# A change to a kernel

A Trainium2 kernel in Tile. Each change is traced through the code before it is run; then its result is given, and at the end why.

## The inputs

The reference program's inputs, by name, type and shape:

~~~text
x: float32 [64, 32, 256]
itok_B_1_198: int32 [64]
itok_B_0_7: int32 [64]
itok_B_0_6: int32 [64]
itok_B_0_15: int32 [64]
L0_cond_weights: float32 [200, 32, 32]
L0_attn_Wq: float32 [2048, 256]
L0_attn_Wk: float32 [2048, 256]
L0_attn_Wv: float32 [2048, 256]
L0_attn_Wg: float32 [2048, 256]
L0_attn_Wo: float32 [256, 2048]
L0_attn_Ws1: float32 [16, 256]
L0_attn_Ws2: float32 [1024, 16]
L0_attn_bs2: float32 [1024]
L0_attn_g_norm_weight: float32 [128]
L0_cond2_Wg: float32 [256, 1024]
L0_cond2_Wu: float32 [256, 1024]
L0_cond2_Wd: float32 [1024, 256]
L0_cond2_Ag: float32 [8, 256, 16]
L0_cond2_Bg: float32 [8, 16, 1024]
L0_cond2_Au: float32 [8, 256, 16]
L0_cond2_Bu: float32 [8, 16, 1024]
L0_cond2_Ad: float32 [8, 1024, 16]
L0_cond2_Bd: float32 [8, 16, 256]
L0_ffn_w1: float32 [682, 256]
L0_ffn_w3: float32 [682, 256]
L0_ffn_w2: float32 [256, 682]
L1_cond_W: float32 [256, 256]
L1_cond_A: float32 [8, 16, 256]
L1_cond_Bm: float32 [8, 256, 16]
L1_cond_scalings: float32 [8]
L1_attn_W_qkv: float32 [256, 768]
L1_attn_b_qkv: float32 [768]
L1_attn_W_dense: float32 [256, 256]
L1_attn_b_dense: float32 [256]
L1_cond2_W: float32 [16, 256, 256]
L1_cond2_b: float32 [16, 256]
L1_ffn_w_gate_up: float32 [1408, 256]
L1_ffn_w_down: float32 [256, 704]
~~~

## The kernel

This version passes the check below. Parts that the changes do not touch are left out, as marked.

~~~python
from contextlib import ExitStack
import numpy as np
import concourse.bass as bass
import concourse.tile as tile
from concourse import mybir
from concourse._compat import with_exitstack
F32 = mybir.dt.float32
I32 = mybir.dt.int32
AF = mybir.ActivationFunctionType
ALU = mybir.AluOpType
AX = mybir.AxisListType
P = 128
B = 64
T = 32
D = 256
# ... lines 16 to 27 left out
def _constants():
# ... lines 29 to 34 left out
    same = p[:, None] // T == p[None, :] // T
    tri = (same & (p[:, None] <= p[None, :])).astype(f)
    put("ident", np.eye(P))
# ... lines 38 to 52 left out
    put("adapter", p // 16)
# ... lines 54 to 59 left out
def mk_kernel(
    ctx: ExitStack,
    tc: tile.TileContext,
    x_in, consts, idxs, condw, wqT, wkT, wvT, wgT, woT, ws1T, ws2T, gnw,
    cg, cu, cd, ag, bg, au, bu, ad, bd,
    f1T, f3T, f2T,
    lwT, laT, lb, lscal,
# ... lines 67 to 69 left out
):
    nc = tc.nc
    MULT, ADD, SUB, MAX, MIN = ALU.mult, ALU.add, ALU.subtract, ALU.max, ALU.min
    ctx.enter_context(tc.manual_schedule())
    keep = ctx.enter_context(tc.tile_pool(name="keep", bufs=1))
    psum = ctx.enter_context(tc.tile_pool(name="psum", bufs=8, space=bass.MemoryType.PSUM))
    def bank():
        return psum.tile([P, 512], F32, tag="ps", name="ps")
# ... lines 78 to 84 left out
    ident = const("ident")
    xq = [keep.tile([P, 2, D], F32, tag=f"x{q}", name=f"x{q}") for q in range(8)]
    def load_x(first, last):
        for q in range(first, last):
            nc.sync.dma_start(
                out=xq[q], in_=x_in[q * 256 : (q + 1) * 256, :].rearrange("(g p) f -> p g f", p=P)
            )
    load_x(0, 2)
    xg = [xq[g // 2][:, g % 2, :] for g in range(NG)]
    itf = keep.tile([P, 224], F32, tag="itf", name="itf")
    def idx(name, of=itf):
        lo, hi = _IDX[name]
        return of[:, lo:hi]
    cidx = keep.tile([P, NG], I32, tag="cidx", name="cidx")
    nc.vector.tensor_copy(idx("cond_tok"), idx("cond_tok", it))
    nc.vector.tensor_scalar(cidx, idx("cond_tok"), 32.0, const("p_mod32"), MULT, ADD)
# ... lines 101 to 105 left out
    m7 = keep.tile([P, B], F32, tag="m7", name="m7")
    m6 = keep.tile([P, B], F32, tag="m6", name="m6")
    def small_tables():
        rest = slice(_IDX["lora"][0], 224)
        nc.vector.tensor_copy(itf[:, rest], it[:, rest])
        nc.vector.tensor_scalar(eidx, idx("expert"), 128.0, const("p"), MULT, ADD)
        nc.vector.tensor_scalar(m7, idx("lora"), const("adapter"), None, ALU.is_equal)
        nc.vector.tensor_scalar(m6, idx("lora2"), const("adapter"), scal, ALU.is_equal, MULT)
    slots = ctx.enter_context(tc.tile_pool(name="slots", bufs=10))
    def slot(name, shape):
        return slots.tile(shape, F32, tag="slot", name=name)
    kept = ctx.enter_context(tc.tile_pool(name="kept", bufs=1))
    f1 = kept.tile([P, 2, 768], F32, tag="f1", name="f1")
    f3 = kept.tile([P, 2, 768], F32, tag="f3", name="f3")
    f2w = kept.tile([P, 6, D], F32, tag="f2w", name="f2w")
    f13 = kept.tile([P, 2, P], F32, tag="f13", name="f13")
    guT = kept.tile([P, 2, 1408], F32, tag="guT", name="guT")
    dnT = kept.tile([P, 6, D], F32, tag="dnT", name="dnT")
    def largest(s, r, v):
        nc.vector.tensor_reduce(s, v, AX.X, MAX, apply_absolute_value=True)
        nc.vector.tensor_scalar(s, s, 1.0 / 127.0, 1e-8, MULT, MAX)
        nc.vector.reciprocal(r, s)
    def rounded(v, s, r):
        nc.vector.tensor_scalar(v, v, r, ROUND, MULT, ADD)
        nc.vector.tensor_scalar(v, v, ROUND, 127.0, SUB, MIN)
        nc.vector.tensor_scalar(v, v, -127.0, s, MAX, MULT)
    def prepare(pool):
        for t, src in ((f1, f1T), (f3, f3T), (f2w, f2T)):
            nc.scalar.dma_start(out=t, in_=src.rearrange("(c p) f -> p c f", p=P))
        nc.gpsimd.memset(dnT[:64, 5, :], 0.0)
        rows = [(wgu[k * P : (k + 1) * P, :], D) for k in range(11)]
        rows += [(wdown[k * P : (k + 1) * P, :], 704) for k in range(2)]
        tiles = {}
# ... lines 139 to 145 stand in the diff
            flat = t.rearrange("p c f -> p (c f)")
            part = pool.tile([P, 1], F32, tag="part", name="part")
            yield
            nc.vector.tensor_reduce(part, flat, AX.X, ADD, apply_absolute_value=True)
            yield
            ps = bank()
            nc.tensor.matmul(ps[:, :1], lhsT=ones, rhs=part, start=True, stop=True)
            s = pool.tile([P, 1], F32, tag="tsc", name="tsc")
            nc.vector.tensor_scalar(s, ps[:, :1], 1.0 / (682 * 256), None, MULT)
            r = pool.tile([P, 1], F32, tag="trc", name="trc")
            nc.vector.reciprocal(r, s)
            for lo in (0, 768):
                v = flat[:, lo : lo + 768]
                yield
                nc.vector.tensor_scalar(v, v, r, ROUND, MULT, ADD)
                nc.vector.tensor_scalar(v, v, ROUND, 1.0, SUB, MIN)
                yield
                nc.vector.tensor_scalar(v, v, -1.0, s, MAX, MULT)
        for i, t in enumerate((f1, f3)):
            nc.gpsimd.tensor_copy(f13[:, :, i * 64 : (i + 1) * 64], t[:, :, 640:704])
        load_row(0)
        load_row(1)
        for k, (_, n) in enumerate(rows):
# ... lines 169 to 171 left out
            yield
            largest(s, r, t)
            rounded(t, s, r)
            yield
            if k < 11:
                ps = bank()
                for c in range(2):
                    nc.tensor.transpose(ps[:, c * P : (c + 1) * P], t[:, c * P : (c + 1) * P], ident)
                nc.scalar.copy(
                    guT[:, :, k * P : (k + 1) * P], ps[:, :D].rearrange("p (c f) -> p c f", c=2)
                )
            else:
                cols = slice((k - 11) * P, (k - 10) * P)
                ps, p5 = bank(), bank()
                for c in range(4):
                    nc.tensor.transpose(ps[:, c * P : (c + 1) * P], t[:, c * P : (c + 1) * P], ident)
                nc.tensor.transpose(p5[:, :P], t[:, 512:640], ident)
                nc.tensor.transpose(p5[:, P : 2 * P], t[:, 576:704], ident)
# ... lines 190 to 196 stand in the diff
        preparing = prepare(s1.enter_context(tc.tile_pool(name="rows", bufs=2)))
        weights = {}
        def load_weights(hq, names=("wq", "wk", "wv", "wg", "wo")):
            got = weights.setdefault(hq, [])
            for name, src in (("wq", wqT), ("wk", wkT), ("wv", wvT), ("wg", wgT)):
                if name not in names:
                    continue
                t = slot(name, [P, 2, 512])
                cols = slice(hq * 512, (hq + 1) * 512)
                if name in ("wv", "wg"):
                    nc.sync.dma_start(out=t, in_=src[:, cols].rearrange("(c p) f -> p c f", p=P))
                else:
                    for c in range(2):
                        halves = src[c * P : (c + 1) * P, cols].rearrange(
                            "p (h half r) -> p half h r", h=4, half=2
                        )
                        for half in range(2):
                            nc.sync.dma_start(
                                out=t[:, c, half * 256 : (half + 1) * 256].rearrange(
                                    "p (h r) -> p h r", h=4
                                ),
                                in_=halves[:, half, :, :],
                            )
                got.append(t)
            if "wo" in names:
                t = slot("wo", [P, 4, D])
# ... lines 223 to 225 left out
                got.append(t)
        def scale_wo(hq):
            t = weights[hq][4]
            nc.vector.tensor_scalar(t, t, gnwt, None, MULT)
# ... lines 230 to 252 left out
        def condition(q):
            banks = [bank(), bank()]
            for gi in range(4):
                g = q * 4 + gi
                w4 = work.tile([P, 4, T], F32, tag="w4", name="w4")
                nc.vector.tensor_tensor(
                    w4,
                    cwt[:, g, :].unsqueeze(1).to_broadcast([P, 4, T]),
                    const("blk4").unsqueeze(2).to_broadcast([P, 4, T]),
                    MULT,
# ... lines 263 to 270 left out
            for c in range(2):
                nc.scalar.copy(hsT[q][:, c, :], banks[c])
        rT = [p1.tile([P, 512], F32, tag=f"rT{q}", name=f"rT{q}") for q in range(2)]
        def low_rank(q):
            half = slice(q % 2 * 64, q % 2 * 64 + 64)
            ps = bank()
# ... lines 277 to 281 left out
            nc.scalar.activation(rT[q // 2][half, :], ps[half, :], AF.Identity, bias=const("row16")[half, :])
# ... lines 283 to 290 left out
        cosb = const("cos").unsqueeze(1).to_broadcast([P, 16, T])
        sinb = const("sin").unsqueeze(1).to_broadcast([P, 16, T])
        steps = [(hq, q) for hq in range(4) for q in range(8)]
        state = [{} for _ in steps]
        def at(i):
            hq, q = steps[i]
            return hq, q, weights[hq], hsT[q // 2], (q % 2) * 256, state[i]
        def project_qk(i, which, pr):
            hq, q, w, hs, lo, s = at(i)
            wt = w[0 if which == "q" else 1]
            ps = bank()
            for half in range(2):
                for c in range(2):
                    nc.tensor.matmul(
                        ps[:, half * 256 : (half + 1) * 256],
                        lhsT=wt[:, c, half * 256 + pr * P : half * 256 + (pr + 1) * P],
# ... lines 307 to 312 left out
            nc.vector.tensor_tensor(by_t(a.rearrange("p h t -> p (h t)")), by_t(ps), cosb, MULT)
            nc.vector.tensor_tensor(by_t(b.rearrange("p h t -> p (h t)")), by_t(ps), sinb, MULT)
            t = work.tile([P, 2, 256], F32, tag=f"{which}T", name=f"{which}T", bufs=2)
            nc.gpsimd.tensor_tensor(t[:, 0, :], a[:, 0, :], b[:, 1, :], SUB)
            nc.gpsimd.tensor_tensor(t[:, 1, :], a[:, 1, :], b[:, 0, :], ADD)
            s[which, pr] = t
        def by_parity(ap):
            return ap.rearrange("p (r e d) -> p r e d", r=2, e=2)
        def project_vg(i, which):
            hq, q, w, hs, lo, s = at(i)
            wt = w[2 if which == "v" else 3]
            for gi in range(2):
                ps = bank()
                for c in range(2):
                    nc.tensor.matmul(
# ... lines 328 to 334 stand in the diff
                    to, of = by_parity(t), by_parity(ps)
                    nc.scalar.activation(to[:, :, 0, :], of[:, :, 0, :], AF.Silu)
                    for half in range(2):
                        here, there = slice(half * 64, half * 64 + 64), slice(64 - half * 64, P - half * 64)
                        nc.scalar.activation(to[here, :, 1, :], of[there, :, 1, :], AF.Silu)
                s[which, gi] = t
        E32 = float(np.exp(np.float32(32.0)))
        def slots_exp(i):
            hq, q, w, hs, lo, s = at(i)
            r, low = rT[q // 4], q // 2 % 2 * 64
            es = work.tile([P, 4, 256], F32, tag="es", name="es")
            banks = [bank(), bank()]
            for major in range(2):
                for i in range(2):
                    rows = slice(low + 32 * i, low + 32 * i + 17)
# ... lines 350 to 362 left out
        def quarters(product):
            for e in range(2):
                for at in range(2):
                    out = at ^ e
                    product(e, slice(64 * at, 64 * at + 64), slice(64 * out, 64 * out + 64))
        def cumsum(i):
            s = state[i]
            banks = [bank(), bank()]
# ... lines 371 to 382 left out
        def scores(i):
            s = state[i]
            banks = [bank(), bank()]
            for gi in range(2):
                for pr in range(2):
                    k = gi * 2 + pr
                    for half in range(2):
                        for e in range(2):
                            r = slice(64 * e, 64 * e + 64)
                            for bp in range(2):
                                tok = slice(gi * P + bp * 64, gi * P + bp * 64 + 64)
                                nc.tensor.matmul(
                                    banks[e][64 * bp : 64 * bp + 64, k * 64 : (k + 1) * 64],
                                    lhsT=s["k", pr][r, half, tok], rhs=s["q", pr][r, half, tok],
                                    start=(half == 0), stop=(half == 1),
                                )
            aT = work.tile([P, 2, 4, 64], F32, tag="aT", name="aT", bufs=1)
            for e in range(2):
                nc.vector.tensor_tensor(
                    aT[:, e, :, :], banks[e][:, :256].rearrange("p (k t) -> p k t", k=4),
                    const("pair_scaled").unsqueeze(1).to_broadcast([P, 4, 64]), MULT,
                )
            s["aT"] = aT
        def attend(i):
            s = state[i]
            banks = [bank(), bank()]
# ... lines 409 to 417 left out
            ok = work.tile([P, 8, 64], F32, tag="ok", name="ok", bufs=1)
            for e in range(2):
                nc.vector.tensor_tensor(
                    ok[:, e * 4 : (e + 1) * 4, :].rearrange("p k m -> p (k m)"), banks[e][:, :256],
                    s["enz"][:, e, :], MULT,
# ... lines 423 to 425 left out
            qv = work.tile([P, 8, 64], F32, tag="qv", name="qv", bufs=1)
# ... lines 427 to 433 left out
        def weigh(i):
            s = state[i]
            qe = work.tile([P, 512], F32, tag="qe", name="qe", bufs=1)
            nc.gpsimd.tensor_tensor(
                qe.rearrange("p (k e m) -> p e k m", k=4, e=2),
                s["qv"].rearrange("p (e k) m -> p e k m", e=2),
                s["enz"].rearrange("p e (k m) -> p e k m", k=4), MULT,
            )
            e2 = work.tile([P, 8], F32, tag="e2", name="e2")
            nc.vector.scalar_tensor_tensor(e2, s["rs"], 1e-5, s["rs"], MULT, MULT)
            s["qe"], s["e2"] = qe, e2
        def turn_qe(i):
            s = state[i]
            ps = bank()
            for k in range(4):
                nc.tensor.transpose(
                    ps[:, k * P : (k + 1) * P], s["qe"][:, k * P : (k + 1) * P], ident
                )
            t = work.tile([P, 4, P], F32, tag="qeT", name="qeT", bufs=1)
            nc.scalar.copy(t.rearrange("p k t -> p (k t)"), ps)
            s["qeT"] = t
        def mix(i):
            s = state[i]
            banks = [bank(), bank()]
            for k in range(4):
                gi, pr = k // 2, k % 2
                for odd in range(2):
                    r = slice(odd * 64, odd * 64 + 64)
                    for bp in range(2):
                        t = slice(bp * 64, bp * 64 + 64)
# ... lines 464 to 469 left out
            w2T = work.tile([P, 2, 4, 64], F32, tag="w2T", name="w2T", bufs=1)
            for odd in range(2):
                nc.vector.tensor_tensor(
                    w2T[:, odd, :, :], banks[odd][:, :256].rearrange("p (k t) -> p k t", k=4),
                    const("pair").unsqueeze(1).to_broadcast([P, 4, 64]), MULT,
                )
            s["w2T"] = w2T
        def values(i):
# ... lines 478 to 480 left out
            po = [bank(), bank()]
# ... lines 482 to 491 left out
            for e in range(2):
                for k in range(4):
                    sq = work.tile([P, P], F32, tag="sq", name="sq", bufs=1)
# ... lines 495 to 498 left out
        def norm(i):
            s = state[i]
            nc.vector.scalar_tensor_tensor(s["f"], s["f"], 1.0 / P, s["e2"], MULT, ADD)
# ... lines 502 to 504 left out
        def gate(i):
# ... lines 506 to 509 left out
            for e in range(2):
                for k in range(4):
                    gi, h = k // 2, k % 2 * 2 + e
                    nc.vector.scalar_tensor_tensor(
                        s["og", gi][:, h, :], s["po"][e][:, k * P : (k + 1) * P],
                        f2[:, e * 4 + k : e * 4 + k + 1], s["g", gi][:, h * P : (h + 1) * P], MULT, MULT,
                    )
        def turn_og(i):
            s = state[i]
            for gi in range(2):
                ps = bank()
                for h in range(4):
                    nc.tensor.transpose(ps[:, h * P : (h + 1) * P], s["og", gi][:, h, :], ident)
                t = work.tile([P, 4, P], F32, tag="ogT", name="ogT")
                to = t.rearrange("p (r e) t -> p r e t", e=2)
                of = ps.rearrange("p (r e t) -> p r e t", r=2, e=2)
                nc.scalar.copy(to[:, :, 0, :], of[:, :, 0, :])
                for half in range(2):
                    here, there = slice(half * 64, half * 64 + 64), slice(64 - half * 64, P - half * 64)
                    nc.scalar.copy(to[:, :, 1, here], of[:, :, 1, there])
                s["ogT", gi] = t
        def leave(i):
            hq, q, w, hs, lo, s = at(i)
            ps = bank()
            for gi in range(2):
                for h in range(4):
                    nc.tensor.matmul(
                        ps[:, gi * D : (gi + 1) * D], lhsT=s["ogT", gi][:, h, :], rhs=w[4][:, h, :],
                        start=(h == 0), stop=(h == 3),
                    )
            xf = xq[q].rearrange("p g f -> p (g f)")
            nc.vector.tensor_tensor(xf, ps, xf, ADD)
            s.clear()
        def turn(n):
# ... lines 544 to 566 stand in the diff
            on(n, project_vg, "g")
            if n < 2:
                low_rank(n + 2)
            if n < 1:
                gather(n + 3)
            if n == 1:
                small_tables()
# ... lines 574 to 582 stand in the diff
                scale_wo(n // 8)
        for _ in preparing:
            pass
# ... lines 586 to 624 stand in the diff
    dw = load_w("dw", [P, 2, D], wdense.rearrange("(c p) f -> p c f", p=P))
# ... lines 626 to 766 stand in the diff
        for gi in range(2):
            for o in range(2):
                ps = bank()
                for k in range(2):
                    nc.tensor.matmul(
                        ps[:, :384], lhsT=c["eT"][:, k, gi * P : (gi + 1) * P],
                        rhs=qkvw[:, k, o * 384 : (o + 1) * 384], start=(k == 0), stop=(k == 1),
                    )
                def part(ap, lo, n):
                    return ap.rearrange("p (h s d) -> p s h d", s=3, d=16)[:, lo : lo + n, :, :]
                bias = qkvb[:, o * 384 : (o + 1) * 384]
                nc.vector.tensor_tensor(
                    qk[:, gi, :, o * 8 : (o + 1) * 8, :], part(ps[:, :384], 0, 2), part(bias, 0, 2), ADD
                )
                for e in range(2):
                    def of_head(ap):
                        return part(ap, 2, 1)[:, 0, :, :].rearrange("p (i e) d -> p i e d", e=2)[:, :, e, :]
                    nc.vector.tensor_tensor(
                        vb[:, gi, o * 4 : (o + 1) * 4, e, e * 16 : (e + 1) * 16],
                        of_head(ps[:, :384]), of_head(bias), ADD,
                    )
        ra = work.tile([P, 64, 4], F32, tag="ra4", name="ra4", bufs=1)
        rb = work.tile([P, 64, 4], F32, tag="rb4", name="rb4", bufs=1)
        v = qk.rearrange("p g s h d -> p (g s h) d")
        def freq(name, lo, n):
            return const(name)[:, lo : lo + n].unsqueeze(1).to_broadcast([P, 64, n])
        nc.vector.tensor_tensor(ra, v[:, :, 0:4], freq("cos4", 0, 4), MULT)
        nc.vector.tensor_tensor(rb[:, :, 0:2], v[:, :, 2:4], freq("sin4", 0, 2), MULT)
        nc.vector.tensor_tensor(rb[:, :, 2:4], v[:, :, 0:2], freq("sin4", 2, 2), MULT)
        nc.vector.tensor_tensor(v[:, :, 0:4], ra, rb, ADD)
        c["qk"] = qk
    def turn_qk(ch):
        c = chunks[ch]
        pq, pk = bank(), bank()
        flat = c["qk"].rearrange("p g s h d -> p g s (h d)")
        for which, ps in ((0, pq), (1, pk)):
            for gi in range(2):
                for o in range(2):
                    k = gi * 2 + o
                    nc.tensor.transpose(
                        ps[:, k * P : (k + 1) * P], flat[:, gi, which, o * P : (o + 1) * P], ident
                    )
        qT = work.tile([P, 4, P], F32, tag="qT2", name="qT2", bufs=1)
        nc.scalar.mul(qT.rearrange("p k t -> p (k t)"), pq, 0.25)
        kb = work.tile([P, 16, 2, T], F32, tag="kb", name="kb", bufs=1)
        nc.vector.tensor_tensor(
            kb, by_batch(pk).unsqueeze(2).to_broadcast([P, 16, 2, T]),
            const("head2").unsqueeze(1).unsqueeze(3).to_broadcast([P, 16, 2, T]), MULT,
        )
        c["qT"], c["kb"] = qT, kb
    def attn_scores(ch, k):
        c = chunks[ch]
        if k == 0:
            c["banks"] = [bank() for _ in range(4)]
        banks = c["banks"]
        for b in range(4):
            for i in range(4):
                r = slice(32 * i, 32 * i + 32)
# ... lines 825 to 832 left out
        s = work.tile([P, 2, 16, T], F32, tag="sc", name="sc", bufs=1)
        of_tile = s.rearrange("p g (o i e) j -> p (g o) i e j", o=2, i=4)
        for i in range(4):
            nc.vector.tensor_tensor(
                of_tile[:, :, i, :, :], banks[i][:, :256].rearrange("p (k e j) -> p k e j", k=4, e=2),
                const("causal").unsqueeze(1).unsqueeze(1).to_broadcast([P, 4, 2, T]), ADD,
# ... lines 839 to 842 left out
        nc.vector.tensor_tensor(flat, flat, mx.unsqueeze(2).to_broadcast([P, 32, T]), SUB)
        c["s"] = flat
    def attn_exp(ch):
        c = chunks[ch]
        flat = c["s"].rearrange("p h j -> p (h j)")
        nc.scalar.activation(flat, flat, AF.Exp)
    def attn_weights(ch):
        c = chunks[ch]
        rs = work.tile([P, 32], F32, tag="rs2", name="rs2")
        nc.vector.tensor_reduce(rs, c["s"], AX.X, ADD)
        nc.vector.reciprocal(rs, rs)
        nc.vector.tensor_tensor(c["s"], c["s"], rs.unsqueeze(2).to_broadcast([P, 32, T]), MULT)
        pT = work.tile([P, 32, T], F32, tag="pT", name="pT", bufs=1)
        nc.vector.transpose(pT.rearrange("p h t -> p (h t)"), c["s"].rearrange("p h j -> p (h j)"))
        c["pT"] = pT
    def attn_values(ch, k):
        c = chunks[ch]
        if k == 0:
            c["banks"] = [bank() for _ in range(4)]
        banks = c["banks"]
        gi, o = k // 2, k % 2
        for e in range(2):
            for i in range(4):
                for b in range(4):
                    r = slice(32 * b, 32 * b + 32)
# ... lines 868 to 874 left out
        aoT = work.tile([P, 4, 4, T], F32, tag="aoT", name="aoT", bufs=1)
        for b in range(4):
            nc.scalar.copy(aoT[:, :, b, :], banks[b][:, :P].rearrange("p (k t) -> p k t", k=4))
        c["aoT"] = aoT
    def attn_out(ch):
        c = chunks[ch]
        ps = bank()
        for gi in range(2):
# ... lines 883 to 889 left out
        nc.vector.tensor_tensor(x, ps, x, ADD)
    experts = {}
    def fetch(ch, b):
        got = experts.setdefault(ch, {})
        if b < 8:
            at, table = eidx[:, ch * 8 + b : ch * 8 + b + 1], ew
            t = work.tile([P, 2, D], F32, tag="we", name="we", bufs=8)
            to = t.rearrange("p c f -> p (c f)")
            got[b] = t
        else:
            at, table = idx("expert_tok", it)[:, ch * 2 + b - 8 : ch * 2 + b - 7], eb
            if b == 8:
                got[8] = work.tile([P, 2, D], F32, tag="eb", name="eb", bufs=1)
            to = got[8][:, b - 8, :]
        row = work.tile([P, 1], I32, tag="at", name="at", bufs=10)
        nc.vector.tensor_copy(row, at)
        nc.gpsimd.indirect_dma_start(
            out=to, out_offset=None, in_=table, in_offset=bass.IndirectOffsetOnAxis(ap=row, axis=0)
        )
    def experts_in(ch):
        c = chunks[ch]
        c["x3T"] = turned(
            lambda gi, k: xq[ch][:, gi, :].rearrange("p (i two) -> p two i", two=2)[:, k, :], "x3T", work, 1
        )
    def run_experts(ch, groups=(0, 1)):
        c = chunks[ch]
        got = experts[ch]
        bias = got[8]
        ps = bank()
        for gi in groups:
            for k in range(2):
                for b in range(4):
                    nc.tensor.matmul(
                        ps[b * T : (b + 1) * T, gi * D : (gi + 1) * D],
# ... lines 924 to 926 left out
        if groups[0] == 0:
            c["y"] = work.tile([P, 2, D], F32, tag="y", name="y", bufs=1)
            c["y3T"] = work.tile([P, 2, 256], F32, tag="y3T", name="y3T", bufs=1)
        g = slice(groups[0], groups[-1] + 1)
        y = c["y"]
        nc.vector.tensor_tensor(y[:, g, :], two(ps)[:, g, :], bias[:, g, :], ADD)
        n = len(groups)
        s = work.tile([P, 2], F32, tag="ys", name="ys")
        r = work.tile([P, 2], F32, tag="yr", name="yr")
        largest(s[:, :n], r[:, :n], y[:, g, :] if n > 1 else y[:, groups[0], :])
        for i, gi in enumerate(groups):
            rounded(y[:, gi, :], s[:, i : i + 1], r[:, i : i + 1])
    def turn_y(ch, groups=(0, 1)):
        c = chunks[ch]
        turned(lambda gi, k: c["y"][:, gi, k * P : (k + 1) * P], "", None, None, groups, c["y3T"])
    def quant_up(ch, gi):
        c = chunks[ch]
        h = work.tile([P, 704], F32, tag="h", name="h")
        for n in range(2):
            pair = []
            for lo in (n * 352, 704 + n * 352):
                ps = bank()
# ... lines 949 to 953 left out
                pair.append(ps)
            sg = work.tile([P, 352], F32, tag="sg2", name="sg2")
            nc.scalar.activation(sg, pair[0][:, :352], AF.Silu)
            nc.vector.tensor_tensor(h[:, n * 352 : (n + 1) * 352], pair[1][:, :352], sg, MULT)
        c["h", gi] = h
    def quant_h(ch, gi):
        h = chunks[ch]["h", gi]
# ... lines 961 to 964 left out
    def turn_h(ch, gi):
        c = chunks[ch]
        if gi == 0:
            c["h3T"] = work.tile([P, 2, 6, P], F32, tag="h3T", name="h3T", bufs=1)
        h, h3T = c["h", gi], c["h3T"]
        ps, last = bank(), bank()
        for k in range(4):
            nc.tensor.transpose(ps[:, k * P : (k + 1) * P], h[:, k * P : (k + 1) * P], ident)
        for k, lo in ((0, 512), (1, 576)):
            nc.tensor.transpose(last[:, k * P : (k + 1) * P], h[:, lo : lo + P], ident)
        nc.scalar.copy(h3T[:, gi, 0:4, :], ps.rearrange("p (k t) -> p k t", k=4))
        nc.scalar.copy(h3T[:, gi, 4:6, :], last[:, :256].rearrange("p (k t) -> p k t", k=2))
    def quant_down(ch, gi):
        c = chunks[ch]
        apart = ch == 7
        if gi == 0:
            c["res"] = work.tile([P, 2, D], F32, tag="res", name="res", bufs=1)
        if gi == 0 or apart:
            c["last"] = bank()
        ps, res = c["last"], c["res"]
        for k in range(6):
            nc.tensor.matmul(
                ps[:, gi * D : (gi + 1) * D], lhsT=c["h3T"][:, gi, k, :], rhs=dnT[:, k, :],
                start=(k == 0), stop=(k == 5),
            )
        if apart:
            nc.vector.tensor_tensor(res[:, gi, :], ps[:, gi * D : (gi + 1) * D], xq[ch][:, gi, :], ADD)
            nc.sync.dma_start(out=out[ch * 256 + gi * P : ch * 256 + (gi + 1) * P, :], in_=res[:, gi, :])
        elif gi == 1:
            nc.vector.tensor_tensor(res, two(ps), xq[ch], ADD)
            nc.sync.dma_start(
                out=out[ch * 256 : (ch + 1) * 256, :].rearrange("(g p) f -> p g f", p=P), in_=res
            )
    def turn2(n):
        def on(i, f, *a):
# ... lines 1000 to 1026 stand in the diff
        on(n - 2, quant_h, 0)
        on(n - 1, fetch, 3)
        on(n, down_adapters)
        on(n - 1, fetch, 4)
        if not last:
            on(n - 2, quant_up, 1)
            on(n - 2, quant_h, 1)
        on(n - 1, fetch, 5)
        on(n, down)
        if not last:
            on(n - 2, turn_h, 0)
            on(n - 2, turn_h, 1)
        on(n - 1, attn_values, 0)
        on(n, ffn_up, 0)
        on(n - 1, attn_values, 1)
        on(n, ffn_up, 1)
        on(n - 1, attn_values, 2)
        on(n, ffn_up, 2)
        on(n - 1, attn_values, 3)
        on(n, ffn_up, 3)
        on(n - 1, fetch, 6)
        on(n, ffn_up, 4)
# ... lines 1049 to 1051 left out
        on(n, ffn_up, 5)
# ... lines 1053 to 1058 left out
        on(n, ffn_down)
# ... lines 1060 to 1064 left out
        on(n, linear_in)
# ... lines 1066 to 1070 left out
        on(n, linear_adapters)
        if last:
            on(n - 1, run_experts)
        on(n + 1, tokens_in)
        on(n, linear)
    def drain():
        quant_down(5, 0)
        qkv(7)
# ... lines 1079 to 1098 left out
        turn_h(6, 1)
        experts_in(7)
        quant_down(6, 1)
        run_experts(7, (0,))
        run_experts(7, (1,))
        turn_y(7, (0,))
        quant_up(7, 0)
        quant_h(7, 0)
        turn_y(7, (1,))
        quant_up(7, 1)
        quant_h(7, 1)
# ... lines 1110 to 1116 stand in the diff
def kernel(**inputs):
    import concourse.bacc as _bacc
    from concourse.bass_utils import run_bass_kernel_spmd as _run
    a = {k: np.asarray(v) for k, v in inputs.items()}
    def per_token(i):
        return np.repeat(i.reshape(NG, 4).T, T, axis=0)
    def to_all(i):
        return np.broadcast_to(i[None, :], (P, i.shape[0]))
    idxs = np.concatenate(
        [
            per_token(a["itok_B_1_198"]), to_all(a["itok_B_0_7"]), to_all(a["itok_B_0_6"]),
# ... lines 1128 to 1131 left out
    def ranks(m):
# ... lines 1133 to 1137 left out
    arrays = {
        "x": a["x"].reshape(B * T, D),
# ... lines 1140 to 1150 left out
        "cg": a["L0_cond2_Wg"],
        "cu": a["L0_cond2_Wu"],
        "cd": a["L0_cond2_Wd"],
        "ag": ranks(a["L0_cond2_Ag"]),
        "bg": a["L0_cond2_Bg"].reshape(P, 1024),
        "au": ranks(a["L0_cond2_Au"]),
        "bu": a["L0_cond2_Bu"].reshape(P, 1024),
        "ad": ranks(a["L0_cond2_Ad"]),
        "bd": a["L0_cond2_Bd"].reshape(P, D),
# ... lines 1160 to 1163 left out
        "laT": a["L1_cond_A"].reshape(P, D).T,
        "lb": a["L1_cond_Bm"].transpose(0, 2, 1).reshape(P, D),
# ... lines 1166 to 1170 left out
        "ew": a["L1_cond2_W"].reshape(16 * P, 2 * D),
# ... lines 1172 to 1177 left out
    for name, v in arrays.items():
        v = np.ascontiguousarray(v)
        sent[f"in_{name}"] = v
        args.append(
            nc.dram_tensor(f"in_{name}", v.shape, mybir.dt.from_np(v.dtype), kind="ExternalInput").ap()
        )
    args.append(nc.dram_tensor("out_0", (B * T, D), F32, kind="ExternalOutput").ap())
# ... lines 1185 to 1187 left out
    return r.results[0]["out_0"].reshape(B, T, D)
~~~

## The check

Each version is built for the chip and then run in the instruction-level simulator with its race detector on. The run must end, and the outputs must be finite and agree with the reference within bounds. A version can fail by a data race, a semaphore race, a deadlock, NaN or inf, wrong values, a read of memory that it has not written, or a refusal by the build. The simulator fills memory that was never written with NaN and refuses most reads of bytes that still belong to an earlier tile. Tile gives a tile its slot at its first write; tiles of one tag take their slots in the order in which the code first writes them, while other ready work may be reordered; a deadlock over slots is found when the kernel is built. The race detector takes semaphore waits and drains, with what follows from them, as order. Queue order serves between TensorE's matmuls and transposes, except in the row-tile case below; on another engine it does not order a compute instruction's write after an earlier compute instruction's read, whatever the distance. It also counts as data races, when nothing orders them, two engines on one PSUM bank and 32-partition quadrant, reads included; two matmuls from different row tiles of one tiling mode into one bank and quadrant; and two Pool instructions in which different Q7 cores both read or both write the same 16 partitions, the cores being counted from each operand's start partition. A wait on an engine's compute instruction covers its earlier compute instructions. Most reads of SBUF or PSUM bytes last written under another tensor's name are refused, padding included.

## Change 1, to the kernel above

~~~diff
--- before.py
+++ after.py
@@ -139,7 +139,7 @@
         def load_row(k):
             if k < len(rows):
                 src, n = rows[k]
-                t = pool.tile([P, n], F32, tag=f"row{n}", name=f"row{n}")
+                t = pool.tile([P, n], F32, tag=f"row{n}", name=f"row{n}", bufs=2 if n == D else 1)
                 nc.scalar.dma_start(out=t, in_=src)
                 tiles[k] = t
         for t in (f1, f3, f2w):
@@ -190,7 +190,178 @@
                 nc.scalar.copy(dnT[:, 0:4, cols], ps.rearrange("p (c f) -> p c f", c=4))
                 nc.scalar.copy(dnT[:, 4, cols], p5[:, :P])
                 nc.scalar.copy(dnT[64:, 5, cols], p5[64:, P : 2 * P])
-            load_row(k + 2)
+            if k != 10:
+                load_row(min(k + 2, 12) if k < 12 else 13)
+    def load(to, src):
+        nc.sync.dma_start(out=to, in_=src)
+        return to
+    mlp = {}
+    def load_mlp(part):
+        if part == 0:
+            mlp["adapters"] = adapters = slot("adapters", [P, 1024])
+            agau = adapters[:, :512].rearrange("p (i c r) -> p i c r", i=2, c=2)
+            with nc.allow_non_contiguous_dma(reason="ranks of an adapter"):
+                load(agau[:, 0, :, :], ag.rearrange("(c p) r -> p c r", p=P))
+                load(agau[:, 1, :, :], au.rearrange("(c p) r -> p c r", p=P))
+            mlp["agau"] = agau
+            mlp["la"] = load(
+                adapters[:, 512:768].rearrange("p (c f) -> p c f", c=2), laT.rearrange("(c p) f -> p c f", p=P)
+            )
+            mlp["lbt"] = load(adapters[:, 768:], lb)
+        if part < 2:
+            for name, src in (("cgt", cg), ("cut", cu)):
+                mlp[name, part] = load(
+                    slot(f"{name}{part}", [P, 2, 512]),
+                    src[:, part * 512 : (part + 1) * 512].rearrange("(c p) f -> p c f", p=P),
+                )
+        if part == 0:
+            mlp["bgt"] = load(slot("bgt", [P, 1024]), bg)
+            mlp["but"] = load(slot("but", [P, 1024]), bu)
+        if part == 2:
+            mlp["adt"] = slot("adt", [P, 8, P])
+            with nc.allow_non_contiguous_dma(reason="ranks of an adapter"):
+                load(mlp["adt"], ad.rearrange("(c p) r -> p c r", p=P))
+        if part >= 2:
+            i = part - 2
+            mlp["cdt", i] = load(
+                slot(f"cdt{i}", [P, 4, D]), cd[i * 512 : (i + 1) * 512, :].rearrange("(c p) f -> p c f", p=P)
+            )
+    first = ctx.enter_context(tc.tile_pool(name="first", bufs=1))
+    chunks = [{} for _ in range(8)]
+    def two(ap):
+        return ap.rearrange("p (g f) -> p g f", g=2)
+    def turned(of, name, pool, bufs=None, groups=(0, 1), to=None):
+        ps = bank()
+        for gi in groups:
+            for c in range(2):
+                nc.tensor.transpose(
+                    ps[:, c * 256 + gi * P : c * 256 + (gi + 1) * P], of(gi, c), ident
+                )
+        t = pool.tile([P, 2, 256], F32, tag=name, name=name, bufs=bufs) if to is None else to
+        cols = slice(groups[0] * P, (groups[-1] + 1) * P)
+        nc.scalar.copy(t[:, :, cols], ps.rearrange("p (c t) -> p c t", c=2)[:, :, cols])
+        return t
+    def of_batch(m, ch):
+        return m[:, ch * 8 : ch * 8 + 8].unsqueeze(2).to_broadcast([P, 8, T])
+    def by_batch(ap):
+        return ap.rearrange("p (b t) -> p b t", t=T)
+    def tokens_in(ch):
+        c = chunks[ch]
+        c["xT"] = turned(lambda gi, k: xq[ch][:, gi, k * P : (k + 1) * P], "xT", first, 2)
+    def adapters_in(ch):
+        c = chunks[ch]
+        ps = bank()
+        for i in range(2):
+            for k in range(2):
+                nc.tensor.matmul(
+                    ps[:, i * 256 : (i + 1) * 256], lhsT=mlp["agau"][:, i, k, :], rhs=c["xT"][:, k, :],
+                    start=(k == 0), stop=(k == 1),
+                )
+        u = first.tile([P, 2, 256], F32, tag="u", name="u")
+        for i in range(2):
+            nc.vector.tensor_tensor(
+                by_batch(u[:, i, :]), by_batch(ps[:, i * 256 : (i + 1) * 256]), of_batch(m7, ch), MULT
+            )
+        c["u"] = u
+        c["hT"] = first.tile([P, 8, 256], F32, tag="hT", name="hT")
+    def gate_up(ch, k):
+        c = chunks[ch]
+        cols = slice(k * P, (k + 1) * P)
+        part = slice(k % 4 * P, (k % 4 + 1) * P)
+        ps = bank()
+        for i, (wt, bt) in enumerate(((mlp["cgt", k // 4], mlp["bgt"]), (mlp["cut", k // 4], mlp["but"]))):
+            o = ps[:, i * 256 : (i + 1) * 256]
+            for j in range(2):
+                nc.tensor.matmul(o, lhsT=wt[:, j, part], rhs=c["xT"][:, j, :], start=(j == 0), stop=False)
+            nc.tensor.matmul(o, lhsT=bt[:, cols], rhs=c["u"][:, i, :], start=False, stop=True)
+        sg = first.tile([P, 256], F32, tag="sg", name="sg", bufs=2)
+        nc.scalar.activation(sg, ps[:, :256], AF.Silu)
+        nc.vector.tensor_tensor(c["hT"][:, k, :], ps[:, 256:], sg, MULT)
+    def down_adapters(ch):
+        c = chunks[ch]
+        ps = bank()
+        for k in range(8):
+            nc.tensor.matmul(
+                ps[:, :256], lhsT=mlp["adt"][:, k, :], rhs=c["hT"][:, k, :], start=(k == 0), stop=(k == 7)
+            )
+        ud = big.tile([P, 256], F32, tag="ud", name="ud")
+        nc.vector.tensor_tensor(by_batch(ud), by_batch(ps[:, :256]), of_batch(m7, ch), MULT)
+        c["ud"] = ud
+    def down(ch):
+        c = chunks[ch]
+        ps = bank()
+        for i in range(2):
+            o = ps[:, i * 256 : (i + 1) * 256]
+            for k in range(8):
+                nc.tensor.matmul(
+                    o, lhsT=mlp["cdt", k // 4][:, k % 4, i * P : (i + 1) * P], rhs=c["hT"][:, k, :],
+                    start=(k == 0), stop=False,
+                )
+            nc.tensor.matmul(o, lhsT=bdt[:, i * P : (i + 1) * P], rhs=c["ud"], start=False, stop=True)
+        yT = big.tile([P, 2, 256], F32, tag="yT", name="yT")
+        nc.scalar.copy(yT.rearrange("p c t -> p (c t)"), ps)
+        c["yT"] = yT
+        c["gT"] = first.tile([P, 8, 256], F32, tag="hT", name="gT")
+    def ffn_up(ch, k):
+        c = chunks[ch]
+        yT, gT = c["yT"], c["gT"]
+        ps = bank()
+        sg = first.tile([P, 256], F32, tag="sg", name="sg", bufs=2)
+        if k < 5:
+            for i, wt in enumerate((f1, f3)):
+                for j in range(2):
+                    nc.tensor.matmul(
+                        ps[:, i * 256 : (i + 1) * 256], lhsT=wt[:, j, k * P : (k + 1) * P],
+                        rhs=yT[:, j, :], start=(j == 0), stop=(j == 1),
+                    )
+            nc.scalar.activation(sg, ps[:, :256], AF.Silu)
+            nc.vector.tensor_tensor(gT[:, k, :], ps[:, 256:], sg, MULT)
+        else:
+            for j in range(2):
+                nc.tensor.matmul(
+                    ps[:, :256], lhsT=f13[:, j, :], rhs=yT[:, j, :], start=(j == 0), stop=(j == 1)
+                )
+            nc.scalar.activation(sg[:64, :], ps[:64, :256], AF.Silu)
+            nc.vector.tensor_tensor(gT[:64, 5, :], ps[64:, :256], sg[:64, :], MULT)
+    def ffn_down(ch):
+        c = chunks[ch]
+        ps = bank()
+        for gi in range(2):
+            for k in range(6):
+                n = P if k < 5 else 64
+                nc.tensor.matmul(
+                    ps[:, gi * D : (gi + 1) * D], lhsT=c["gT"][:n, k, gi * P : (gi + 1) * P],
+                    rhs=f2w[:n, k, :], start=(k == 0), stop=(k == 5),
+                )
+        x = xq[ch].rearrange("p g f -> p (g f)")
+        nc.vector.tensor_tensor(x, ps, x, ADD)
+    def linear_in(ch):
+        c = chunks[ch]
+        c["xT"] = turned(lambda gi, k: xq[ch][:, gi, k * P : (k + 1) * P], "xT", first, 2)
+        nc.gpsimd.tensor_tensor(xq[ch], xq[ch], db.unsqueeze(1).to_broadcast([P, 2, D]), ADD)
+    def linear_adapters(ch):
+        c = chunks[ch]
+        ps = bank()
+        for k in range(2):
+            nc.tensor.matmul(
+                ps[:, :256], lhsT=mlp["la"][:, k, :], rhs=c["xT"][:, k, :], start=(k == 0), stop=(k == 1)
+            )
+        xa = big.tile([P, 256], F32, tag="xa", name="xa")
+        nc.vector.tensor_tensor(by_batch(xa), by_batch(ps[:, :256]), of_batch(m6, ch), MULT)
+        c["xa"] = xa
+    def linear(ch):
+        c = chunks[ch]
+        ps = bank()
+        for i in range(2):
+            o = ps[:, i * 256 : (i + 1) * 256]
+            for k in range(2):
+                nc.tensor.matmul(
+                    o, lhsT=lw[:, k, i * P : (i + 1) * P], rhs=c["xT"][:, k, :], start=(k == 0), stop=False
+                )
+            nc.tensor.matmul(o, lhsT=mlp["lbt"][:, i * P : (i + 1) * P], rhs=c["xa"], start=False, stop=True)
+        eT = big.tile([P, 2, 256], F32, tag="eT", name="eT", bufs=2)
+        nc.scalar.copy(eT.rearrange("p c t -> p (c t)"), ps)
+        c["eT"] = eT
     with ExitStack() as s1:
         p1 = s1.enter_context(tc.tile_pool(name="p1", bufs=1))
         work = s1.enter_context(tc.tile_pool(name="work", bufs=2))
@@ -328,7 +499,7 @@
                         ps, lhsT=hs[:, c, lo + gi * P : lo + (gi + 1) * P], rhs=wt[:, c, :],
                         start=(c == 0), stop=(c == 1),
                     )
-                t = work.tile([P, 512], F32, tag=which, name=which, bufs=4)
+                t = work.tile([P, 512], F32, tag=which, name=which, bufs=2 if which == "v" else 3)
                 if which == "v":
                     nc.scalar.copy(t, ps)
                 else:
@@ -544,23 +715,37 @@
             def on(i, f, *a):
                 if 0 <= i < len(steps):
                     f(i, *a)
+            def more(count=1):
+                if n >= len(steps) - 1:
+                    for _ in range(count):
+                        next(beyond)
             def ahead():
                 if 2 <= n < len(steps):
                     next(preparing, None)
             on(n, scores)
+            if n == len(steps):
+                more(2)
             on(n - 1, mix)
             on(n + 1, slots_exp)
+            if n == len(steps) - 1:
+                more()
             on(n - 2, leave)
+            if n < len(steps) + 1:
+                more()
             on(n + 1, project_qk, "q", 0)
             on(n + 1, project_qk, "k", 0)
             if n < 2:
                 condition(n + 2)
             on(n - 1, values)
             on(n, attend)
+            if n < len(steps) + 1:
+                more()
             on(n + 1, cumsum)
             on(n - 1, norm)
             on(n + 1, project_qk, "q", 1)
             on(n + 1, project_qk, "k", 1)
+            if n == len(steps):
+                more(2)
             on(n - 1, gate)
             on(n, weigh)
             on(n, project_vg, "v")
@@ -574,9 +759,22 @@
             ahead()
             on(n, turn_qe)
             on(n - 1, turn_og)
+            if n == len(steps):
+                more()
             ahead()
+        def chunk_0():
+            tokens_in(0)
+            yield
+            adapters_in(0)
+            yield
+            for k in range(8):
+                gate_up(0, k)
+                yield
+        beyond = chunk_0()
         for n in range(-1, len(steps) + 2):
             turn(n)
+            if n in (25, 30, 31, 33):
+                load_mlp((25, 30, 31, 33).index(n))
             if n in (8, 16):
                 load_weights(n // 8 + 1)
             if n % 8 == 0 and n < 32:
@@ -586,39 +784,9 @@
     w = ctx.enter_context(tc.tile_pool(name="w", bufs=1))
     big = ctx.enter_context(tc.tile_pool(name="big", bufs=1))
     work = ctx.enter_context(tc.tile_pool(name="work2", bufs=2))
-    def load(to, src):
-        nc.sync.dma_start(out=to, in_=src)
-        return to
     def load_w(name, shape, src):
         return load(w.tile(shape, F32, tag=name, name=name), src)
-    adapters = slot("adapters", [P, 1024])
-    agau = adapters[:, :512].rearrange("p (i c r) -> p i c r", i=2, c=2)
-    with nc.allow_non_contiguous_dma(reason="ranks of an adapter"):
-        load(agau[:, 0, :, :], ag.rearrange("(c p) r -> p c r", p=P))
-        load(agau[:, 1, :, :], au.rearrange("(c p) r -> p c r", p=P))
-    cgt, cut = [], []
-    def load_gate_up(half):
-        for to, name, src in ((cgt, "cgt", cg), (cut, "cut", cu)):
-            to.append(load(
-                slot(f"{name}{half}", [P, 2, 512]),
-                src[:, half * 512 : (half + 1) * 512].rearrange("(c p) f -> p c f", p=P),
-            ))
-    load_gate_up(0)
-    bgt = load(slot("bgt", [P, 1024]), bg)
-    but = load(slot("but", [P, 1024]), bu)
-    load_gate_up(1)
-    adt = slot("adt", [P, 8, P])
-    with nc.allow_non_contiguous_dma(reason="ranks of an adapter"):
-        load(adt, ad.rearrange("(c p) r -> p c r", p=P))
-    cdt = [
-        load(slot(f"cdt{i}", [P, 4, D]), cd[i * 512 : (i + 1) * 512, :].rearrange("(c p) f -> p c f", p=P))
-        for i in range(2)
-    ]
     bdt = load_w("bdt", [P, D], bd)
-    la = adapters[:, 512:768].rearrange("p (c f) -> p c f", c=2)
-    lbt = adapters[:, 768:]
-    load(la, laT.rearrange("(c p) f -> p c f", p=P))
-    load(lbt, lb)
     lw = load_w("lw", [P, 2, D], lwT.rearrange("(c p) f -> p c f", p=P))
     qkvw = load_w("qkvw", [P, 2, 768], wqkv.rearrange("(c p) f -> p c f", p=P))
     qkvb = load_w("qkvb", [P, 768], bqkv.partition_broadcast(P))
@@ -626,141 +794,6 @@
     db = load_w("db", [P, D], bdense.partition_broadcast(P))
     vb = w.tile([P, 2, 8, 2, 32], F32, tag="vb", name="vb")
     nc.gpsimd.memset(vb.rearrange("p g i e d -> p (g i e d)"), 0.0)
-    chunks = [{} for _ in range(8)]
-    def two(ap):
-        return ap.rearrange("p (g f) -> p g f", g=2)
-    def turned(of, name, pool, bufs=None, groups=(0, 1), to=None):
-        ps = bank()
-        for gi in groups:
-            for c in range(2):
-                nc.tensor.transpose(
-                    ps[:, c * 256 + gi * P : c * 256 + (gi + 1) * P], of(gi, c), ident
-                )
-        t = pool.tile([P, 2, 256], F32, tag=name, name=name, bufs=bufs) if to is None else to
-        cols = slice(groups[0] * P, (groups[-1] + 1) * P)
-        nc.scalar.copy(t[:, :, cols], ps.rearrange("p (c t) -> p c t", c=2)[:, :, cols])
-        return t
-    def of_batch(m, ch):
-        return m[:, ch * 8 : ch * 8 + 8].unsqueeze(2).to_broadcast([P, 8, T])
-    def by_batch(ap):
-        return ap.rearrange("p (b t) -> p b t", t=T)
-    def tokens_in(ch):
-        c = chunks[ch]
-        c["xT"] = turned(lambda gi, k: xq[ch][:, gi, k * P : (k + 1) * P], "xT", big, 2)
-    def adapters_in(ch):
-        c = chunks[ch]
-        ps = bank()
-        for i in range(2):
-            for k in range(2):
-                nc.tensor.matmul(
-                    ps[:, i * 256 : (i + 1) * 256], lhsT=agau[:, i, k, :], rhs=c["xT"][:, k, :],
-                    start=(k == 0), stop=(k == 1),
-                )
-        u = big.tile([P, 2, 256], F32, tag="u", name="u")
-        for i in range(2):
-            nc.vector.tensor_tensor(
-                by_batch(u[:, i, :]), by_batch(ps[:, i * 256 : (i + 1) * 256]), of_batch(m7, ch), MULT
-            )
-        c["u"] = u
-        c["hT"] = big.tile([P, 8, 256], F32, tag="hT", name="hT")
-    def gate_up(ch, k):
-        c = chunks[ch]
-        cols = slice(k * P, (k + 1) * P)
-        part = slice(k % 4 * P, (k % 4 + 1) * P)
-        ps = bank()
-        for i, (wt, bt) in enumerate(((cgt[k // 4], bgt), (cut[k // 4], but))):
-            o = ps[:, i * 256 : (i + 1) * 256]
-            for j in range(2):
-                nc.tensor.matmul(o, lhsT=wt[:, j, part], rhs=c["xT"][:, j, :], start=(j == 0), stop=False)
-            nc.tensor.matmul(o, lhsT=bt[:, cols], rhs=c["u"][:, i, :], start=False, stop=True)
-        sg = work.tile([P, 256], F32, tag="sg", name="sg")
-        nc.scalar.activation(sg, ps[:, :256], AF.Silu)
-        nc.vector.tensor_tensor(c["hT"][:, k, :], ps[:, 256:], sg, MULT)
-    def down_adapters(ch):
-        c = chunks[ch]
-        ps = bank()
-        for k in range(8):
-            nc.tensor.matmul(
-                ps[:, :256], lhsT=adt[:, k, :], rhs=c["hT"][:, k, :], start=(k == 0), stop=(k == 7)
-            )
-        ud = big.tile([P, 256], F32, tag="ud", name="ud")
-        nc.vector.tensor_tensor(by_batch(ud), by_batch(ps[:, :256]), of_batch(m7, ch), MULT)
-        c["ud"] = ud
-    def down(ch):
-        c = chunks[ch]
-        ps = bank()
-        for i in range(2):
-            o = ps[:, i * 256 : (i + 1) * 256]
-            for k in range(8):
-                nc.tensor.matmul(
-                    o, lhsT=cdt[k // 4][:, k % 4, i * P : (i + 1) * P], rhs=c["hT"][:, k, :],
-                    start=(k == 0), stop=False,
-                )
-            nc.tensor.matmul(o, lhsT=bdt[:, i * P : (i + 1) * P], rhs=c["ud"], start=False, stop=True)
-        yT = big.tile([P, 2, 256], F32, tag="yT", name="yT")
-        nc.scalar.copy(yT.rearrange("p c t -> p (c t)"), ps)
-        c["yT"] = yT
-        c["gT"] = big.tile([P, 8, 256], F32, tag="hT", name="gT")
-    def ffn_up(ch, k):
-        c = chunks[ch]
-        yT, gT = c["yT"], c["gT"]
-        ps = bank()
-        sg = work.tile([P, 256], F32, tag="sg", name="sg")
-        if k < 5:
-            for i, wt in enumerate((f1, f3)):
-                for j in range(2):
-                    nc.tensor.matmul(
-                        ps[:, i * 256 : (i + 1) * 256], lhsT=wt[:, j, k * P : (k + 1) * P],
-                        rhs=yT[:, j, :], start=(j == 0), stop=(j == 1),
-                    )
-            nc.scalar.activation(sg, ps[:, :256], AF.Silu)
-            nc.vector.tensor_tensor(gT[:, k, :], ps[:, 256:], sg, MULT)
-        else:
-            for j in range(2):
-                nc.tensor.matmul(
-                    ps[:, :256], lhsT=f13[:, j, :], rhs=yT[:, j, :], start=(j == 0), stop=(j == 1)
-                )
-            nc.scalar.activation(sg[:64, :], ps[:64, :256], AF.Silu)
-            nc.vector.tensor_tensor(gT[:64, 5, :], ps[64:, :256], sg[:64, :], MULT)
-    def ffn_down(ch):
-        c = chunks[ch]
-        ps = bank()
-        for gi in range(2):
-            for k in range(6):
-                n = P if k < 5 else 64
-                nc.tensor.matmul(
-                    ps[:, gi * D : (gi + 1) * D], lhsT=c["gT"][:n, k, gi * P : (gi + 1) * P],
-                    rhs=f2w[:n, k, :], start=(k == 0), stop=(k == 5),
-                )
-        x = xq[ch].rearrange("p g f -> p (g f)")
-        nc.vector.tensor_tensor(x, ps, x, ADD)
-    def linear_in(ch):
-        c = chunks[ch]
-        c["xT"] = turned(lambda gi, k: xq[ch][:, gi, k * P : (k + 1) * P], "xT", big, 2)
-        nc.gpsimd.tensor_tensor(xq[ch], xq[ch], db.unsqueeze(1).to_broadcast([P, 2, D]), ADD)
-    def linear_adapters(ch):
-        c = chunks[ch]
-        ps = bank()
-        for k in range(2):
-            nc.tensor.matmul(
-                ps[:, :256], lhsT=la[:, k, :], rhs=c["xT"][:, k, :], start=(k == 0), stop=(k == 1)
-            )
-        xa = big.tile([P, 256], F32, tag="xa", name="xa")
-        nc.vector.tensor_tensor(by_batch(xa), by_batch(ps[:, :256]), of_batch(m6, ch), MULT)
-        c["xa"] = xa
-    def linear(ch):
-        c = chunks[ch]
-        ps = bank()
-        for i in range(2):
-            o = ps[:, i * 256 : (i + 1) * 256]
-            for k in range(2):
-                nc.tensor.matmul(
-                    o, lhsT=lw[:, k, i * P : (i + 1) * P], rhs=c["xT"][:, k, :], start=(k == 0), stop=False
-                )
-            nc.tensor.matmul(o, lhsT=lbt[:, i * P : (i + 1) * P], rhs=c["xa"], start=False, stop=True)
-        eT = big.tile([P, 2, 256], F32, tag="eT", name="eT", bufs=2)
-        nc.scalar.copy(eT.rearrange("p c t -> p (c t)"), ps)
-        c["eT"] = eT
     def qkv(ch):
         c = chunks[ch]
         qk = work.tile([P, 2, 2, 16, 16], F32, tag="qk", name="qk", bufs=1)
@@ -1000,27 +1033,35 @@
             if 0 <= i < 8:
                 f(i, *a)
         last = n == 7
-        on(n, adapters_in)
-        on(n - 1, qkv)
-        on(n, gate_up, 0)
-        on(n, gate_up, 1)
+        begun = n == 0
+        if not begun:
+            on(n, adapters_in)
+            on(n - 1, qkv)
+            on(n, gate_up, 0)
+            on(n, gate_up, 1)
         on(n - 1, turn_qk)
-        on(n, gate_up, 2)
+        if not begun:
+            on(n, gate_up, 2)
         on(n - 2, experts_in)
-        on(n, gate_up, 3)
+        if not begun:
+            on(n, gate_up, 3)
         on(n - 1, attn_scores, 0)
         on(n - 2, run_experts)
         on(n - 1, attn_scores, 1)
-        on(n, gate_up, 4)
+        if not begun:
+            on(n, gate_up, 4)
         on(n - 1, attn_scores, 2)
-        on(n, gate_up, 5)
+        if not begun:
+            on(n, gate_up, 5)
         on(n - 1, attn_scores, 3)
         on(n - 1, fetch, 0)
-        on(n, gate_up, 6)
+        if not begun:
+            on(n, gate_up, 6)
         on(n - 1, attn_exp)
         on(n - 1, fetch, 1)
         on(n - 2, turn_y)
-        on(n, gate_up, 7)
+        if not begun:
+            on(n, gate_up, 7)
         on(n - 1, attn_weights)
         on(n - 1, fetch, 2)
         on(n - 2, quant_up, 0)
@@ -1110,7 +1151,6 @@
         for gi in range(2):
             turn_h(7, gi)
             quant_down(7, gi)
-    tokens_in(0)
     for n in range(8):
         turn2(n)
     drain()
~~~

### Trace

1. Hunks in order.
- `load_row`: the tag `row704` drops to `bufs=1`; `row256` keeps 2.
- The end of the `prepare` loop gets new load indices. The chunk functions, `load`, `load_mlp` and pool `first` (tags xT, u, hT, sg) move in front of `s1`.
- `project_vg`: tag `v` goes from 4 to 2 buffers, `g` from 4 to 3.
- `turn`: `more` calls are interleaved. `chunk_0`, `beyond` and the `load_mlp` calls after turns 25, 30, 31, 33 are new.
- After `s1`: the old loads and the old function copies go away; `bdt`, `lw` and the rest stay.
- `turn2`: `begun` skips chunk 0's adapters and gate_up. The final `tokens_in(0)` is removed.

2. Row loads. Do all 13 rows arrive once, before use? Rows 0 and 1 load first. With k=0..9, `min(k + 2, 12)` gives 2..11. k=10 loads nothing. k=11 gives min(13, 12)=12. k=12 calls `load_row(13)`, stopped by `if k < len(rows)`. Row 11 is loaded at the end of k=9 and used at k=11; row 12 at the end of k=11, used at k=12.
With one `row704` slot, row 12's DMA sits on the ACT queue and waits for the transposes of row 11. Those are issued earlier on TensorE, and the `dnT` copies precede the DMA on ACT. Nothing among the transposes waits for an ACT instruction behind the DMA, so no cycle arises. Lines 169-171 are left out; presumably they fetch the tile and scales, and nothing rests on that.

3. Buffers of `v`. Each step writes two tiles, in `on(n, project_vg, "v")`. Who reads step n-1's tiles? `attend(n-1)` ran in turn n-1 before they existed. `mix`, `values`, `norm` and `gate` of n-1 come earlier in turn n than `on(n, project_vg, "v")`, and `turn_og` and `leave` read og and ogT as printed. So every possible reader of v(n-1) that is printed is issued before v(n) is written, and two slots are enough. The ACT copy waits for TensorE's `values(n-1)`, which needs `w2T` and `qeT`, both made from instructions in front of that copy. The matmul lines of `values` (482-491) are left out, but their place in the turn is printed.

4. Buffers of `g`. `gate(n-1)` reads `s["g", gi]` before `on(n, project_vg, "g")` in turn n. Two would do; three leave one spare. The allocation of og stands in left-out 506-509, so its tag is not visible. Nothing printed puts it under `v` or `g`.

5. Count of `more` against `chunk_0`. Yields: 1 (tokens_in) + 1 (adapters_in) + 8 (gate_up) = 10. len(steps)=32.
Turn 31: after slots_exp 1, after leave 1, after attend 1, that is 3. The tests for `n == len(steps)` fail.
Turn 32: 2 + 1 + 1 + 2 + 1 = 7.
Turn 33: `n < len(steps) + 1` is 33 < 33, false, so 0.
The total is 10, so the tenth `next` returns at gate_up(0,7)'s yield and no StopIteration arises. Turn 31 covers tokens_in, adapters_in and gate_up(0,0); turn 32 covers gate_up 1..7.

6. Is chunk 0's input final at turn 31? `xq[0]` is last changed by `leave` of step 24 (hq=3, q=0), issued in turn 26. Later leaves up to turn 33 touch q=5..7. `tokens_in(0)` on TensorE waits for the Vector add. `m7` is written by `small_tables` at n=1. The bytes read are final.

7. Slots. Ten slots; hq 2 and hq 3 fill them at turn 24. Last uses for hq 2: project_qk of step 23 in turn 22, project_vg in turn 23, leave(23) in turn 25. `load_mlp(0)` after turn 25 takes five: adapters, cgt0, cut0, bgt, but. Part 1 after turn 30: cgt1, cut1 take the slots of wq and wk, last read by project_qk(31) in turn 30. Part 2 after turn 31: adt, cdt0 take wv and wg, last read by project_vg(31) in turn 31. Part 3 after turn 33: cdt1 takes wo, last read by leave(31) in turn 33. The sum is 10, and each first write follows the releasing reads in the code. No printed sync DMA is stuck behind these waits with something that the readers need.

8. Are the mlp operands loaded before their reads? adapters_in (turn 31) reads `mlp["agau"]`, part 0. gate_up(0,0..3) reads `("cgt", 0)`, `("cut", 0)`, bgt, but, all part 0. gate_up(0,4..7) in turn 32 reads the keys with 1, set after turn 30. `down_adapters` and `down` in turn2(0) read adt and both cdt, set after 31 and 33. agau covers 2·2·128=512 columns, la columns 512:768, lbt 768:1024, as before. No key is missing and no byte is unwritten.

9. Names. Moving definitions before `s1` could let a later `def` overwrite one. The printed names in `s1` (condition, low_rank, at, scores, attend, values, norm, gate, turn, quarters, by_parity and so on) match none of load, two, turned, of_batch, by_batch, gate_up, down, linear. Lines such as 230-252 are unseen. `work` is rebound after `s1`, but the moved functions that run inside `s1` use `first` only. `big`, `bdt`, `db` and `lw` are first read in turn2, after their assignment.

10. PSUM banks. Could the added banks starve the held `po` pair? A normal turn has po 2, attend 2, cumsum 2, and two project_qk banks before `gate`. In turn 31, step 32 does not exist, so po 2, attend 2 and one gate_up bank lie there. In turn 32: po 2 and three gate_up banks. That is fewer than 8. Each gate_up bank is freed by Silu on ACT and the product on VectorE, behind earlier work. Different banks keep the engines apart; for one bank Tile orders the ACT and Vector reads. The PSUM page of the Trainium skill counts even two reads of one bank and quadrant as a collision, yet here the product reads `sg`, which Silu writes, so it waits anyway. In gate_up the group at 0:256 ends before the group at 256:512 starts, so `first_mm` clearing another group's bits does no harm.

11. `first` tags. hT(0) is allocated in adapters_in and written in gate_up, then gT shares the tag with one slot: the `ffn_up` write waits for `down`'s matmuls, issued earlier. xT order stays tokens_in(0), linear_in(0), tokens_in(1) on two slots. With `begun`, turn2(0) omits only adapters_in, gate_up and qkv(-1), the last out of range. So each of chunk 0's parts runs exactly once.

12. Space. `first` holds 4096 + 2048 + 8192 + 2048 = 16384 bytes per partition. Phase 1 gives back 2816 + 4096 + 2048 = 8960, so it grows by 7424. Phase 2 merely moves the same tags. The constants and several tiles of `s1` are left out, so the total cannot be formed; this is the remaining doubt.

13. Weighing. No certain fault was met. The riskiest new access is gate_up of chunk 0 reading cgt1/cut1 in slots that still served wq and wk of hq 3; `if n in (25, 30, 31, 33)` places part 1 after turn 30, whose project_qk is their last reader. The forecast is a pass, with SBUF space, then an unseen name or tag, as what could upset it.

Verdict before the run: it passes the check (chance of passing: 83 in 100).

### Result

The version passed the check.

## Why change 1 passed

A near version deadlocked:

~~~text
DeadlockException: Deadlock detected!
Tile cut0_7671 (needed by I-7672, InstDMACopy from kernel.py::195) is waiting for a slot of tag 'slot' of pool 'slots' (bufs=10); all of that tag's slots are held by adapters_7664, cgt0_7669, wg_2790, wg_5087, wk_5080, wo_2792, wo_5089, wq_5075, wv_2788, wv_5085.
Tile row704_6779 (needed by I-6780, InstDMACopy from kernel.py::143) is waiting for a slot of tag 'row704' (without tag= or offset=, a tile's tag is its name) of pool 'rows' (bufs=1); all of that tag's slots are held by row704_6492.
If the tiles on a line above must be live at the same time, raise bufs= for their tag or give some of them another tag.
[cut]
~~~

From that version to this one:

~~~diff
--- before.py
+++ after.py
@@ -191,5 +191,6 @@
                 nc.scalar.copy(dnT[:, 4, cols], p5[:, :P])
                 nc.scalar.copy(dnT[64:, 5, cols], p5[64:, P : 2 * P])
-            load_row(k + 2)
+            if k != 10:
+                load_row(min(k + 2, 12) if k < 12 else 13)
     def load(to, src):
         nc.sync.dma_start(out=to, in_=src)
~~~

The easiest break is the second `row704` load. The change gives that tag `bufs=1 if n != D` in effect, yet rows 11 and 12 are both 704 wide. In the near version `load_row(k + 2)` at the end of k=10 puts row 12's `nc.scalar.dma_start` on the ACT queue before any k=11 work. It needs the slot that row 11 holds: the message says `row704_6779` waits while `row704_6492` holds the one slot. Row 11 is freed only by its k=11 transposes. The code yields before those, so work of the turns lies between, with `nc.scalar` copies behind the stuck DMA. Likely TensorE and VectorE then wait for such a copy and those transposes never run. The message names the slot, not this path back.

The `cut0_7671` line is likely a consequence: `wv_2788` and `wg_2790` are never released, so sync's `load` stalls as well.

`if k != 10:` with `min(k + 2, 12) if k < 12 else 13` moves row 12's load to the end of k=11. Row 11's last transposes and the `dnT` copies are then issued earlier, so the wait ends. The deciding rule, from the code and the message: a slot's release must not depend on instructions queued behind the one that waits for it.

The trace in hindsight. The forecast was right. Step 2 decided it: row 12 loads at the end of k=11, behind row 11's transposes and copies. The near version confirms that this order matters. Step 13 ranked the `cgt1`/`cut1` slots as riskiest, while the printed near failure lies in `row704`.

Step 6 is false in "Later leaves up to turn 33 touch q=5..7": after turn 26 they are steps 25 to 31, so q=1..7; q=5..7 holds from turn 31 on. The conclusion about `xq[0]` stands.

Steps 2, 3, 4, 9 and 12 rested partly on left-out lines. The pass settles, for this build, the open doubts about SBUF space, unseen names and tags; it says nothing further about the chip.

To carry over. When a tag's buffers are cut to one in a prefetching loop, check that each load into it is issued after the previous tile's last reader, especially when the load's queue also carries copies that other engines need.
